# A change to a kernel

A Trainium2 kernel in raw Bass. Each change is traced through the code before it is run; then its result is given, and at the end why.

## The inputs

From the reference program:

~~~python
kernel_name = 'mk_xattn_ffn_d2_seqx_r8_ca89b7'
~~~

The reference program's inputs, by name, type and shape:

~~~text
x: float32 [64, 128, 128]
fside_BxSxS_0: float32 [64, 128, 128]
ctx_1024: float32 [64, 120, 128]
L0_xattn_Wq: float32 [128, 128]
L0_xattn_bq: float32 [128]
L0_xattn_Wk: float32 [128, 128]
L0_xattn_bk: float32 [128]
L0_xattn_Wv: float32 [128, 128]
L0_xattn_bv: float32 [128]
L0_xattn_Wp: float32 [128, 128]
L0_xattn_bp: float32 [128]
L0_ffn_wqkv: float32 [24, 128]
L0_ffn_w1: float32 [8, 704, 128]
L0_ffn_w2: float32 [8, 128, 352]
L1_xattn_W_q: float32 [128, 128]
L1_xattn_b_q: float32 [128]
L1_xattn_W_k: float32 [128, 128]
L1_xattn_b_k: float32 [128]
L1_xattn_W_v: float32 [128, 128]
L1_xattn_b_v: float32 [128]
L1_xattn_W_o: float32 [128, 128]
L1_xattn_b_o: float32 [128]
L1_ffn_Wg: float32 [8, 128]
L1_ffn_bg: float32 [8]
L1_ffn_W1: float32 [8, 64, 128]
L1_ffn_W2: float32 [8, 128, 64]
~~~

## The kernel

This version passes the check below. Parts that the changes do not touch are left out, as marked.

~~~python
import concourse.bass as bass
from concourse import mybir
from contextlib import ExitStack, contextmanager
import numpy as np
F32 = mybir.dt.float32
BF16 = mybir.dt.bfloat16
I32 = mybir.dt.int32
ACT = mybir.ActivationFunctionType
ALU = mybir.AluOpType
AX = mybir.AxisListType
B, S, D = 64, 128, 128
H, DH = 16, 8
SC = 120
E = 8
GB = 4
NG = B // GB
# ... lines 17 to 30 left out
    def sem(name):
        held.append(nc.alloc_semaphore(tag + name))
        return held[-1]
# ... lines 34 to 36 left out
class Group:
    def __init__(self, pair, par):
        self.pair, self.par = pair, par
    def __add__(self, k):
        t = self.par + k
        return Group(self.pair + t // 2 if t // 2 else self.pair, t % 2)
    @property
    def n(self):
        return self.pair * 2 + self.par
    @property
    def exists(self):
        return not isinstance(self.pair, int) or 0 <= self.n < NG
def wait(eng, sem, value):
    if isinstance(value, int) and value <= 0:
        return
    eng.wait_ge(sem, value)
def wait_apart(eng, sem, value, passed):
    if isinstance(value, int):
        return wait(eng, sem, value)
    eng.wait_ge(sem, value)
    eng.sem_inc(passed, 1)
# ... lines 58 to 60 left out
def attention_layer(nc, x_in, x_out, side_t_in, ctx_in, ctx_t_in, layer, consts, route, stacks, ys=None, expert_w=None):
    first = layer == 0
# ... lines 63 to 71 left out
    ident, ident_bf, wq, wk, wv, wo, bq, bk, bv_bc, bo_bc, half_neg = consts
    q_scr = nc.dram_tensor(tag + "q_rows", (2, 2, NPART, NPART, DH, H, 2, S), BF16, kind="Internal").ap()
    k_scr = nc.dram_tensor(tag + "k_rows", (2, 2, NPART, DH, H, 2, NK), BF16, kind="Internal").ap()
    NX = 6 if first else 7
# ... lines 76 to 124 left out
    with ExitStack() as c:
        sb = lambda name, shape, dt=F32: c.enter_context(nc.sbuf_tensor(tag + name, shape, dt))
        pb = lambda name, shape, dt=F32: c.enter_context(nc.psum_tensor(tag + name, shape, dt))
        sem = c.enter_context(phase_semaphores(nc, tag))
        two = lambda f: [f(0), f(1)]
        x_t = [sb(f"x{i}", [S, GB, D]) for i in range(NX)]
# ... lines 131 to 133 left out
        mv = sb("mv", [S, GB, 2])
        rstd = sb("rstd", [S, GB])
        xn = sb("xn", [S, GB, D])
# ... lines 137 to 154 left out
        out_t = two(lambda p: sb(f"out{p}", [S, GB, D]))
# ... lines 156 to 160 left out
        x_loaded = two(lambda p: sem(f"x_loaded{p}"))
        src_loaded = [sem(f"src_loaded{i}") for i in range(NS)]
        if first:
            ctx_loaded, ctx_T_loaded = two(lambda p: sem(f"ctx_loaded{p}")), two(lambda p: sem(f"ctx_T_loaded{p}"))
            ctx_cast = sem("ctx_cast")
        stored = two(lambda p: sem(f"stored{p}"))
        if not first:
            routed_added = [two(lambda p: sem(f"routed_added{p}{k}")) for k in range(TOP)]
# ... lines 169 to 172 left out
        aggregated, rstd_ready, normed = sem("aggregated"), sem("rstd_ready"), sem("normed")
        stats_ready, eps_added = sem("stats_ready"), sem("eps_added")
        misc_filled, misc_emptied = sem("misc_filled"), two(lambda p: sem(f"misc_emptied{p}"))
        q_split, k_split, v_ctx_ready = sem("q_split"), sem("k_split"), sem("v_ctx_ready")
        res_ready, split_step = sem("res_ready"), sem("split_step")
        q_cleared, first_split, steps = sem("q_cleared"), sem("first_split"), [0]
        passed = sem("passed")
        stack_filled = two(lambda p: sem(f"stack_filled{p}"))
# ... lines 181 to 194 left out
        def emptied(eng, gj, name, b=0):
            n = job_done(gj, name, b) - 1
            if n >= 0:
                eng.wait_ge(misc_emptied[n % 2], n // 2 + 1)
        if first:
            rt = Router(nc, c, route, sem, out_t, passed, emptied)
# ... lines 201 to 204 left out
        def _(sp):
            def load_x(gl):
                q = gl.par
                emptied(sp, gl + -NX, "OP")
                if not first:
                    wait(sp, routed_added[0][q], gl.pair * 16)
                sp.dma_start(x_t[gl.n % NX][:], x_in[gl.n]).then_inc(x_loaded[q], 16)
# ... lines 212 to 222 left out
            def load_expert_weights():
                sp.wait_ge(max_filled, NG * GB * MT_PER_B)
                sp.wait_ge(sc_filled, NG * UPS * len(CHUNKS))
                sp.dma_start(stacks.w1(), expert_w[0]).then_inc(route.w1_loaded, 16)
                sp.dma_start(stacks.w2(), expert_w[1]).then_inc(route.w2_loaded, 16)
            def zero_spare_rows():
                for k in range(E):
                    sp.dma_start(route.xs[SPARE + k * S:SPARE + (k + 1) * S], route.zeros[:, E + k]).then_inc(route.zeroed, 16)
            def zero_end_rows():
                sp.wait_ge(route.ends_ready, 1)
                for e in range(E):
                    row = sp.value_load(route.end_row[0:1, e:e + 1], min_val=e * REGION, max_val=e * REGION + TOKENS)
                    sp.dma_start(route.xs[bass.ds(row, S)], route.zeros[:, e]).then_inc(route.zeroed, 16)
            def step(g):
# ... lines 237 to 246 left out
                def scratch_free(gs, pr):
                    if gs.exists:
                        wait(sp, st_loaded[gs.par][pr], (gs.pair + 1) * 16 * 2 * NPART)
# ... lines 250 to 268 left out
                def store(gs):
                    emptied(sp, gs, "OP")
                    sp.dma_start(x_out[gs.n], out_t[gs.par][:]).then_inc(stored[gs.par], 16)
# ... lines 272 to 322 left out
            sp.wait_ge(stored[0], NG // 2 * 16)
            sp.wait_ge(stored[1], NG // 2 * 16)
        @block.gpsimd
        def _(pool):
# ... lines 327 to 337 left out
            def fill_rest(p):
                nc.gpsimd.memset(k_st[p][:].rearrange("r t h b s -> r (t h b s)").bitcast(I32), ONE_ONE).then_inc(stack_filled[p], 1)
                pool.wait_ge(stack_filled[p], 1)
            def add_routed(g4, k):
                if not g4.exists:
                    return
                if k == 0:
                    pool.wait_ge(x_loaded[g4.par], (g4.pair + 1) * 16)
                else:
                    pool.wait_ge(routed_added[0][g4.par], (g4.pair + 1) * 16)
                rows = bass.ts(g4.n * TOP + k, S * GB)
                pool.dma_start(x_t[g4.n % NX][:], ys[rows].rearrange("(s b) d -> s b d", b=GB),
                               accum_op=ALU.add).then_inc(routed_added[k][g4.par], 16)
            def step(g):
# ... lines 352 to 357 stand in the diff
                        pool.wait_ge(ctx_cast, g2.n + 1)
                        split([kf[:], ctx_T[g2.par][:]], k_parts, k_split, (g2.n - 1) * 4)
                    if g3.exists:
                        wait_apart(pool, aggregated, g3.n + 1, passed)
                        nc.gpsimd.tensor_scalar(rstd[:], mv[:, :, 1], EPS, None, ALU.add).then_inc(eps_added, 1)
                        wait_apart(pool, eps_added, g3.n + 1, passed)
                        nc.gpsimd.tensor_tensor(rstd[:], rstd[:], half_neg[:], ALU.pow).then_inc(rstd_ready, 1)
                    if g1.exists:
                        wait_apart(pool, pv_done, (g1.n - 1) * UPS, passed)
                        wait_apart(pool, ctx_loaded[g1.par], (g1.pair + 1) * 16, passed)
                        nc.gpsimd.tensor_copy(
                            v_t[1][g1.par][:, :, :, 0:DH],
                            ctx_t[g1.par][:].rearrange("s b (h d) -> s b h d", d=DH)).then_inc(v_ctx_ready, 1)
                    if later:
# ... lines 372 to 393 stand in the diff
                        for b in range(GB):
# ... lines 395 to 405 stand in the diff
                        nc.gpsimd.tensor_scalar(rstd[:], mv[:, :, 1], EPS, None, ALU.add).then_inc(eps_added, 1)
                        wait(pool, eps_added, g3.n + 1)
                        nc.gpsimd.tensor_tensor(rstd[:], rstd[:], half_neg[:], ALU.pow).then_inc(rstd_ready, 1)
                    if g3.n == 0:
                        deviation()
                    if later:
                        emptied(pool, g2, "QP")
# ... lines 413 to 418 left out
                        split([kf[:]], k_parts, k_split, (g3.n - 1) * 4)
                    if g3.exists and g3.n > 0:
                        deviation()
                    add_routed(g + 4, 1)
                    if g.exists:
                        pool.wait_ge(normed, g.n + 1)
                        r = x_t[g.n % NX]
# ... lines 426 to 433 stand in the diff
            if first:
                rt.scattering_done(pool)
        @block.scalar
        def _(act):
            def evac(g, k, job):
                _, _, name, b = job
                gj = g + job_group(*job)
                act.wait_ge(misc_filled, job_no(g, k) + 1)
                misc, bank_emptied = misc_banks[job_no(g, k) % 2], misc_emptied[job_no(g, k) % 2]
                n0 = KEYS[0]
                by_batch = lambda n: misc[:, 0:GB * n].rearrange("r (b s) -> r b s", b=GB)
# ... lines 445 to 455 left out
                elif name == "MT":
                    pr = b // 2
                    if (gj + -1).exists:
                        act.wait_ge(shift_loaded[(gj + -1).par][pr], ((gj + -1).pair + 1) * 32)
# ... lines 460 to 472 left out
            def cast_context(g2):
                act.wait_ge(ctx_T_loaded[g2.par], (g2.pair + 1) * 16)
# ... lines 475 to 511 left out
        def _(dve):
# ... lines 513 to 516 left out
            def clear_rest(p):
                nc.vector.memset(q_st[p][:].rearrange("r t h b s -> r (t h b s)").bitcast(I32), 0).then_inc(q_cleared, 1)
            def set_ones(p):
                nc.vector.memset(k_st[p][:].rearrange("r t h b s -> r (t h b s)").bitcast(I32), ONE_ONE).then_inc(stack_filled[p], 1)
# ... lines 521 to 526 left out
            def evac(g, k, job):
# ... lines 528 to 530 left out
                misc, bank_emptied = misc_banks[job_no(g, k) % 2], misc_emptied[job_no(g, k) % 2]
                if name == "XT":
                    nc.vector.tensor_copy(xnT[:], misc[:]).then_inc(bank_emptied, 1)
                elif name == "VP":
                    n = KEYS[0]
                    wait(dve, pv_done, (gj.n - 1) * UPS)
                    nc.vector.tensor_tensor(
# ... lines 538 to 540 left out
                        ALU.add).then_inc(bank_emptied, 1)
                elif name == "OB":
# ... lines 543 to 547 left out
                    nc.vector.tensor_tensor(att[:, b], o_v[:, :, 0:DH], rden[:].unsqueeze(2).to_broadcast([S, H, DH]),
                                            ALU.mult).then_inc(bank_emptied, 1)
                elif name == "AT":
                    nc.vector.tensor_copy(attT[:], misc[:]).then_inc(bank_emptied, 1)
                elif name == "OP":
                    dve.wait_ge(res_ready, gj.n + 1)
                    wait(dve, stored[gj.par], gj.pair * 16)
                    nc.vector.tensor_tensor(out_t[gj.par][:].rearrange("s b d -> s (b d)"), misc[:],
                                            x_t[gj.n % NX][:].rearrange("s b d -> s (b d)"), ALU.add).then_inc(bank_emptied, 1)
            def statistics(g3, part):
                if part == 0:
                    if first:
                        dve.wait_ge(x_loaded[g3.par], (g3.pair + 1) * 16)
                    else:
                        dve.wait_ge(routed_added[1][g3.par], (g3.pair + 1) * 16)
                    wait(dve, aggregated, g3.n)
                if part < 2:
                    for b in range(2 * part, 2 * part + 2):
                        nc.vector.bn_stats(stats[:, b], x_t[g3.n % NX][:, b]).then_inc(stats_ready, 1)
                else:
                    wait_apart(dve, stats_ready, (g3.n + 1) * GB, passed)
                    if first:
                        wait(dve, normed, g3.n)
                    for b in range(GB):
                        last = nc.vector.bn_aggr(mv[:, b], stats[:, b])
                    last.then_inc(aggregated, 1)
            def normalise(g3, part):
                if part == 0:
                    dve.wait_ge(rstd_ready, g3.n + 1)
                    wait(dve, misc_filled, job_done(g3 + -1, "XT"))
                for b in range(2 * part, 2 * part + 2):
                    last = nc.vector.tensor_scalar(xn[:, b], x_t[g3.n % NX][:, b], mv[:, b, 0:1], rstd[:, b:b + 1],
                                                   ALU.subtract, ALU.mult)
                if part == 1:
                    last.then_inc(normed, 1)
            if first:
                INPUT_STAGES = {
                    (0, 3): (statistics, 0), (1, 0): (statistics, 1), (1, 1): (statistics, 2),}
            else:
                INPUT_STAGES = {(2, 0): (statistics, 0), (2, 1): (statistics, 1), (3, 0): (statistics, 2),
# ... lines 588 to 613 left out
            def split_first_group(g0):
                if first:
                    emptied(dve, g0, "KP")
                    dve.wait_ge(ctx_cast, 1)
                    split_first([kf[:], ctx_T[0][:]], k_parts, k_split)
                emptied(dve, g0, "QP")
                dve.wait_ge(k_split, 1)
                split_first([qf[:]], q_parts, q_split)
            def split_first_keys(g0):
                emptied(dve, g0, "KP")
                split_first([kf[:]], k_parts, k_split)
            def between(g, u, k):
                if (u, k) in INPUT_STAGES and (g + 3).exists:
                    stage, part = INPUT_STAGES[u, k]
                    stage(g + 3, part)
                if first and (u, k) in ROUTE_STAGES:
# ... lines 630 to 635 stand in the diff
                    clear_rest(1)
                    set_ones(1)
                if not first and g.n == -3:
                    split_first_keys(g + 3)
                if not first and g.n == -2:
                    split_first_group(g + 2)
                for u in range(UPS):
                    for what, i in UNIT:
                        if what == "job":
                            for k, j in jobs_at(g, u, i, ON_DVE):
                                evac(g, k, j)
                        elif what == "max":
                            if g1.exists:
                                row_maxima(g1, u // 2, (u % 2) * MT_PER_U + i)
                            between(g, u, i)
                    if u % 4 == 3 and g1.exists:
                        shift_parts(g1, u // 4)
                    if first and (g.n, u) == (NG, 4):
                        for k in range(TOP):
                            rt.normalise(dve, nc.vector, g + -1, k)
                if first and g.n == -2:
                    split_first_group(g + 2)
            run_steps(dve, step, LAST_STEP)
            if first:
                rt.tile_table(dve)
        @block.tensor
        def _(pe):
            mm = nc.tensor.matmul
            def fill(g, k, job):
                _, _, name, b = job
                gj = g + job_group(*job)
                n = job_no(g, k)
                misc = misc_banks[n % 2]
                wait(pe, misc_emptied[n % 2], n // 2)
                if name in ("RX", "RQ", "RC"):
                    rt.fill(pe, gj, name, misc).then_inc(misc_filled, 1)
                    return
                if name == "XT":
                    pe.wait_ge(normed, gj.n + 1)
# ... lines 675 to 703 left out
            def scores(g, u, i):
# ... lines 705 to 707 left out
                if i == 0 and hf == 0 and b % 2 == 0:
                    pe.wait_ge(shift_loaded[p][b // 2], (g.pair + 1) * 32)
# ... lines 710 to 716 left out
            def max_tile(g, b, k):
                p = g.par
                i = mx_no(g, b, k)
                if k == 0 and b % 2 == 0:
                    pe.wait_ge(st_loaded[p][b // 2], (g.pair + 1) * 16 * 2 * NPART)
# ... lines 722 to 766 left out
def constants(nc, c, w_attn, b_attn, b_rows, wqkv_t, route):
    sb = lambda name, shape, dt=F32: c.enter_context(nc.sbuf_tensor("C_" + name, shape, dt))
    ident, ident_bf, half_neg = sb("ident", [128, 128]), sb("ident_bf", [128, 128], BF16), sb("half_neg", [S, GB])
    w, bias, bias_bc = sb("w", [D, 8, D]), sb("bias", [D, 4]), sb("bias_bc", [S, 4, D])
    route.ident, route.half_neg = ident, half_neg
    route.before, route.ones, route.wT = sb("before", [128, 128], BF16), sb("ones", [128, 128], BF16), sb("wT", [D, 3 * E])
    with ExitStack() as p:
        sem = p.enter_context(phase_semaphores(nc, "C_"))
# ... lines 775 to 777 left out
        def _(sp):
            sp.dma_start(bias[:], b_attn).then_inc(bias_loaded, 16)
            sp.dma_start(w[:], w_attn).then_inc(route.consts_loaded, 16)
            sp.dma_start(bias_bc[:], b_rows.unsqueeze(0).to_broadcast([S, 4, D])).then_inc(route.consts_loaded, 16)
            sp.dma_start(route.wT[:], wqkv_t).then_inc(route.consts_loaded, 16)
        @block.gpsimd
        def _(pool):
# ... lines 785 to 802 left out
            done(nc.gpsimd.iota(route.zeros[:, :, D + 1].bitcast(I32), pattern=[[S, 2 * E]], base=TOKENS * TOP,
                                channel_multiplier=1))
        @block.vector
        def _(dve):
            dve.wait_ge(made, 1)
            nc.vector.tensor_copy(ident_bf[:], ident[:])
            dve.wait_ge(bias_loaded, 16)
            for layer in range(2):
                nc.vector.tensor_scalar(bias[:, 2 * layer:2 * layer + 1], bias[:, 2 * layer:2 * layer + 1], float(DH) ** -0.5, None, ALU.mult)
    return [(ident, ident_bf, *(w[:, 4 * layer + i] for i in range(4)), bias[:, 2 * layer:2 * layer + 1],
             bias[:, 2 * layer + 1:2 * layer + 2], bias_bc[:, 2 * layer], bias_bc[:, 2 * layer + 1], half_neg) for layer in range(2)]
TOKENS = B * S
F = 352
# ... lines 816 to 821 stand in the diff
ROUTED_ROWS = SPARE + E * S
FC = (F + 127) // 128
FP = FC * 128
def loop_groups(eng, step):
    for n in range(-3, 2):
        step(Group(n // 2, n % 2))
    with eng.Fori(1, NG // 2 - 2) as pair:
        step(Group(pair, 0))
        step(Group(pair, 1))
    for n in range(NG - 4, NG + 2):
        step(Group(n // 2, n % 2))
class Router:
    def __init__(self, nc, c, route, sem, out_t, passed, emptied):
        self.nc, self.route = nc, route
        self.out_t, self.passed, self.emptied = out_t, passed, emptied
# ... lines 837 to 843 stand in the diff
        self.max, self.sum, self.weighted, self.logits = (sb(n, [S, GB, E]) for n in ("max", "sum", "weighted", "logits"))
        self.top, self.top_i = sb("top", [S, GB, 8]), sb("top_i", [S, GB, 8], mybir.dt.uint32)
        self.idx_f, self.gap, self.e2 = sb("idx_f", [S, GB, TOP]), sb("gap", [S, GB]), sb("e2", [S, GB])
        self.den, self.g0 = sb("den", [S, GB]), sb("g0", [S, GB])
        self.picked, self.picked_pos = sb("picked", [S, GB, TOP, E]), sb("picked_pos", [S, GB, TOP, E])
        self.hits = sb("hits", [S, GB, E], BF16)
        self.ranks, self.pos = sb("ranks", [S, GB + 1, E]), sb("pos", [S, GB, E])
# ... lines 851 to 860 stand in the diff
        ins.then_inc(self.order, 1)
    def after(self, dve, g, result):
        wait_apart(dve, self.order, g.n * len(self.CHAIN) + self.CHAIN.index(result) + 1, self.passed)
    def statistics(self, dve, g, part):
        if part == 0:
            self.emptied(dve, g, "OP")
            wait(dve, self.aggregated, g.n)
        if part < 2:
            for b in range(2 * part, 2 * part + 2):
# ... lines 870 to 886 stand in the diff
            q, k = self.qkv[:, :, 0:E], self.qkv[:, :, E:2 * E]
            self.emptied(dve, g, "RQ")
            self.made(v.tensor_tensor(self.products[:], q.unsqueeze(3).to_broadcast(full),
                                      k.unsqueeze(2).to_broadcast(full), ALU.mult))
        elif part == 1:
            self.after(dve, g, "products")
            self.made(v.tensor_reduce(self.max[:], self.products[:], AX.X, ALU.max))
        else:
            self.after(dve, g, "max")
            v.tensor_tensor(self.products[:], self.products[:], self.max[:].unsqueeze(3).to_broadcast(full),
                            ALU.subtract).then_inc(self.shifted, 1)
    def weigh(self, dve, g, part):
        v, full = self.nc.vector, [S, GB, E, E]
        if part == 0:
            wait_apart(dve, self.exp_ready, g.n + 1, self.passed)
# ... lines 902 to 904 left out
    def form_logits(self, dve, g, part):
# ... lines 906 to 918 left out
    def pick(self, dve, g, part):
        v, picks = self.nc.vector, [S, GB, TOP, E]
        if part == 0:
            self.after(dve, g, "top")
            v.tensor_tensor(self.gap[:], self.top[:, :, 1], self.top[:, :, 0], ALU.subtract).then_inc(self.gap_ready, 1)
# ... lines 924 to 932 left out
        else:
            self.after(dve, g, "picked")
            v.tensor_tensor(self.hits[:], self.picked[:, :, 0], self.picked[:, :, 1], ALU.add).then_inc(self.hits_ready, 1)
    def form_slots(self, dve, g, part):
        v, picks = self.nc.vector, [S, GB, TOP, E]
        if part == 0:
            wait_apart(dve, self.e2_ready, g.n + 1, self.passed)
            v.tensor_scalar(self.den[:], self.e2[:], 1.0, None, ALU.add)
            self.emptied(dve, g, "RC")
            self.made(v.tensor_tensor(self.pos[:], self.ranks[:, 0:GB],
                                      self.route.count[:].unsqueeze(1).to_broadcast([S, GB, E]), ALU.add))
        elif part == 1:
            self.after(dve, g, "pos")
            v.tensor_tensor(self.route.count[:], self.route.count[:], self.ranks[:, GB], ALU.add)
            v.reciprocal(self.g0[:], self.den[:])
            self.made(v.tensor_tensor(self.picked_pos[:], self.picked[:], self.pos[:].unsqueeze(2).to_broadcast(picks), ALU.mult))
        elif part == 2:
            self.after(dve, g, "picked_pos")
# ... lines 951 to 960 stand in the diff
        links = [0]
        def link(ins):
            links[0] += 1
            ins.then_inc(r.table_order, 1)
            dve.wait_ge(r.table_order, links[0])
        dve.wait_ge(self.order, NG * len(self.CHAIN))
        v.tensor_copy(r.end_row[:], r.count[0:1]).then_inc(r.ends_ready, 1)
        link(v.tensor_tensor(r.nf[:], r.count[:], r.region0[:], ALU.subtract))
        link(v.tensor_scalar(r.ni[:], r.nf[:], float(S - 1), None, ALU.add))
# ... lines 970 to 972 left out
        for e in range(1, E):
            link(v.tensor_tensor(r.te[:, e:e + 1], r.te[:, e - 1:e], r.ntf[:, e:e + 1], ALU.add))
# ... lines 975 to 983 left out
    def take(self, act, g, name, misc):
        if name == "RX":
            return self.nc.scalar.copy(self.xnT[:], misc[:])
        if name == "RQ":
            return self.nc.scalar.copy(self.qkv[:].rearrange("s b e -> s (b e)"), misc[:, 0:GB * 3 * E])
        return self.nc.scalar.copy(self.ranks[:].rearrange("s b e -> s (b e)"), misc[:, 0:(GB + 1) * E])
    def exponents(self, act, g):
        act.wait_ge(self.shifted, g.n + 1)
        self.nc.scalar.activation(self.exps[:], self.products[:], ACT.Exp).then_inc(self.exp_ready, 1)
    def gap_exponent(self, act, g):
        act.wait_ge(self.gap_ready, g.n + 1)
        self.nc.scalar.activation(self.e2[:], self.gap[:], ACT.Exp).then_inc(self.e2_ready, 1)
    def fill(self, pe, g, name, misc):
        mm = self.nc.tensor.matmul
# ... lines 998 to 1004 stand in the diff
                last = mm(misc[:, b * 3 * E:(b + 1) * 3 * E], self.xnT[:, b * S:(b + 1) * S], self.route.wT[:],
                          start=True, stop=True)
        else:
            pe.wait_ge(self.hits_ready, g.n + 1)
            hits = self.hits[:].rearrange("s b e -> s (b e)")
            for b in range(GB + 1):
                for earlier in range(b):
                    last = mm(misc[:, b * E:(b + 1) * E], self.route.ones[:], hits[:, earlier * E:(earlier + 1) * E],
                              start=(earlier == 0), stop=(b == GB and earlier == b - 1))
                if b < GB:
                    last = mm(misc[:, b * E:(b + 1) * E], self.route.before[:], hits[:, b * E:(b + 1) * E],
# ... lines 1016 to 1040 stand in the diff
    (6, 3): (1, Router.form_products, 0), (7, 1): (1, Router.form_products, 1), (7, 3): (1, Router.form_products, 2),
}
class Stacks:
    def __init__(self, nc, c):
        two = lambda name, columns: [c.enter_context(nc.sbuf_tensor(f"{name}{p}", [128, columns], BF16)) for p in range(2)]
        self.q, self.k = two("stack_q", 4 * H * S), two("stack_k", 4 * H * (S + SC))
    def of_queries(self, p):
# ... lines 1048 to 1056 left out
        sb = lambda name, shape, dt=F32: c.enter_context(nc.sbuf_tensor("route_" + name, shape, dt))
        sem = c.enter_context(phase_semaphores(nc, "route_"))
        self.consts_loaded, self.w1_loaded, self.w2_loaded = sem("consts_loaded"), sem("w1_loaded"), sem("w2_loaded")
        self.zeroed, self.ends_ready, self.table_order = sem("zeroed"), sem("ends_ready"), sem("table_order")
        self.xs = xs
        self.count, self.region0 = sb("count", [S, E]), sb("region0", [S, E])
        self.iota_e, self.iota_ei = sb("iota_e", [S, E]), sb("iota_ei", [S, E], I32)
        self.row_i = sb("row_i", [S, TOP, GB], I32)
# ... lines 1065 to 1071 left out
def expert_tiles(nc, ys, route, stacks):
    xs, tile_row, tile_expert = route.xs, route.tile_row, route.tile_expert
    with ExitStack() as c:
        sb = lambda name, shape, dt=F32: c.enter_context(nc.sbuf_tensor("M_" + name, shape, dt))
        pb = lambda name, shape, dt=F32: c.enter_context(nc.psum_tensor("M_" + name, shape, dt))
        sem = c.enter_context(phase_semaphores(nc, "M_"))
        two = lambda f: [f(0), f(1)]
        ident = route.ident
        W1, W2 = 2 * FP, FC * D
        w1_all, w2_all = stacks.w1(), stacks.w2()
        NX, NY, NW, PIECES = 6, 4, 3, 16
        w1 = [sb(f"w1_{i}", [D, W1]) for i in range(NW)]
        w2 = [sb(f"w2_{i}", [128, W2]) for i in range(NW)]
        x_t = [sb(f"x{i}", [S, ROW]) for i in range(NX)]
# ... lines 1086 to 1091 left out
        x_loaded = [sem(f"x_loaded{i}") for i in range(NX)]
# ... lines 1093 to 1106 left out
        def _(sp):
            sp.wait_ge(route.zeroed, 2 * E * 16)
            def step(t):
                tl = t + 3
                if has(tl):
                    if has(tl - NX):
                        sp.wait_ge(y_stored[(tl - NX) % NY], ((tl - NX) // NY + 1) * 16)
                    r = row_of(sp, tl)
                    sp.dma_start(x_t[tl % NX][:], xs[bass.ds(r, S)]).then_inc(x_loaded[tl % NX], 16)
            run(step)
        @block.gpsimd
        def _(pool):
            pool.wait_ge(route.w2_loaded, 16)
            def step(t):
                tw, ts = t + 2, t - 1
                if has(tw):
                    e_w = expert_of(pool, tw)
                    wait(pool, y_done, tw - NW + 1)
                    nc.gpsimd.tensor_copy(w2[tw % NW][:], w2_all[:, bass.ds(e_w * W2, W2)]).then_inc(w2_ready, 1)
                if has(ts):
                    pool.wait_ge(y_ready, ts + 1)
                    token_row = x_t[ts % NX][:, D + 1:D + 2].bitcast(mybir.dt.uint32)
                    nc.gpsimd.indirect_dma_start(
                        out=ys, out_offset=bass.IndirectOffsetOnAxis(ap=token_row, axis=0),
                        in_=y_t[ts % NY][:], in_offset=None).then_inc(y_stored[ts % NY], 16)
# ... lines 1132 to 1135 left out
        def _(pe):
            def step(t):
                tx, th, ty = t + 2, t + 1, t
                if has(tx):
                    p = tx % 2
                    pe.wait_ge(x_loaded[tx % NX], (tx // NX + 1) * 16)
                    wait(pe, xT_ready, tx - 1)
                    nc.tensor.transpose(ps_x[p][:, 0:S], x_t[tx % NX][:, 0:D], ident[:]).then_inc(x_turned, 1)
# ... lines 1144 to 1164 left out
        def _(act):
            act.wait_ge(route.w1_loaded, 16)
            def step(t):
                tw, th = t + 3, t + 1
                if has(tw):
                    e_w = expert_of(act, tw)
                    wait(act, g_done, tw - NW + 1)
                    nc.scalar.copy(w1[tw % NW][:], w1_all[:, bass.ds(e_w * W1, W1)]).then_inc(w1_ready, 1)
# ... lines 1173 to 1179 left out
        def _(dve):
# ... lines 1181 to 1186 left out
            def step(t):
# ... lines 1188 to 1193 left out
                if has(th):
# ... lines 1195 to 1198 left out
                    nc.vector.tensor_tensor(hT[p][:], act_a[p][:], ps_g[p][:, 0:FC * S], ALU.mult).then_inc(hT_ready, 1)
                if 0 <= t - PIECES < PIECES:
                    prepare_stacks(t - PIECES)
                if has(ty):
# ... lines 1203 to 1205 left out
                    nc.vector.tensor_scalar(y_t[ty % NY][:], ps_y[p][:, 0:D], x_t[ty % NX][:, D:D + 1], None,
                                            ALU.mult).then_inc(y_ready, 1)
            run(step)
R = 64
ER = E * R
SCALING = 2.0
def adapter_layer(nc, x_v, o_v, wg_t, bg, W1_t, W2_t):
    with ExitStack() as c:
        sb = lambda name, shape, dt=F32: c.enter_context(nc.sbuf_tensor("F_" + name, shape, dt))
        pb = lambda name, shape, dt=F32: c.enter_context(nc.psum_tensor("F_" + name, shape, dt))
        sem = c.enter_context(phase_semaphores(nc, "F_"))
        two = lambda f: [f(0), f(1)]
        ident, half_neg, euler = sb("ident", [128, 128]), sb("half_neg", [S, GB]), sb("euler", [S, GB])
# ... lines 1219 to 1221 left out
        x_t = two(lambda p: sb(f"x{p}", [S, GB, D]))
        res_t = two(lambda p: sb(f"res{p}", [S, GB, D]))
        stats, mv, rstd, xn = sb("stats", [S, GB, 6]), sb("mv", [S, GB, 2]), sb("rstd", [S, GB]), sb("xn", [S, GB, D])
# ... lines 1225 to 1227 left out
        diff, e2, den, gates = sb("diff", [S, GB]), sb("e2", [S, GB]), sb("den", [S, GB]), sb("gates", [S, GB, TOP])
# ... lines 1229 to 1232 left out
        out_t = two(lambda p: sb(f"out{p}", [S, GB, D]))
# ... lines 1234 to 1236 left out
        passed, order = sem("passed"), sem("order")
        x_loaded, res_loaded, stored = (two(lambda p: sem(f"{n}{p}")) for n in ("x_loaded", "res_loaded", "stored"))
# ... lines 1239 to 1248 left out
        def _(sp):
            def load_weights():
                sp.dma_start(wgT[:], wg_t).then_inc(loaded, 16)
                sp.dma_start(bg_bc[:], bg.unsqueeze(0).to_broadcast([S, E])).then_inc(loaded, 16)
                sp.dma_start(w1T[:], W1_t).then_inc(loaded, 16)
                sp.dma_start(w2T[:], W2_t).then_inc(loaded, 16)
            def step(g):
                g3, gm = g + 3, g + -1
                if g3.exists:
                    wait_apart(sp, normed, g3.n - 1, passed)
                    sp.dma_start(x_t[g3.par][:], x_v[g3.n]).then_inc(x_loaded[g3.par], 16)
# ... lines 1260 to 1264 left out
                if gm.exists:
                    wait_apart(sp, summed, (gm.n + 1) * GB, passed)
                    sp.dma_start(o_v[gm.n], out_t[gm.par][:]).then_inc(stored[gm.par], 16)
            loop_groups(sp, step)
            for p in range(2):
                sp.wait_ge(stored[p], NG // 2 * 16)
        @block.gpsimd
        def _(pool):
            nc.gpsimd.memset(half_neg[:], -0.5).then_inc(cleared, 1)
            pool.wait_ge(cleared, 1)
            nc.gpsimd.memset(ident[:], 0.0).then_inc(cleared, 1)
# ... lines 1276 to 1281 left out
            nc.gpsimd.memset(euler[:], float(np.e)).then_inc(cleared, 1)
            pool.wait_ge(cleared, 4)
            def step(g):
                g1, g2 = g + 1, g + 2
                if g2.exists:
                    wait_apart(pool, aggregated, g2.n + 1, passed)
                    nc.gpsimd.tensor_scalar(rstd[:], mv[:, :, 1], EPS, None, ALU.add).then_inc(eps_added, 1)
                    wait_apart(pool, eps_added, g2.n + 1, passed)
                    nc.gpsimd.tensor_tensor(rstd[:], rstd[:], half_neg[:], ALU.pow).then_inc(rstd_ready, 1)
                if g1.exists:
                    wait_apart(pool, gap_ready, g1.n + 1, passed)
                    nc.gpsimd.tensor_tensor(e2[:], euler[:], diff[:], ALU.pow).then_inc(e2_ready, 1)
            loop_groups(pool, step)
        @block.tensor
        def _(pe):
            pe.wait_ge(made, 1)
            def step(g):
                g1 = g + 1
                for b in range(GB):
                    if b == 0 and g1.exists:
                        pe.wait_ge(normed, g1.n + 1)
# ... lines 1303 to 1306 left out
                    if b == 1 and g1.exists:
# ... lines 1308 to 1310 left out
                        wait(pe, gap_ready, g1.n)
# ... lines 1312 to 1357 left out
        def _(dve):
            v_ = nc.vector
            dve.wait_ge(made, 2)
            def step(g):
                g1, g2 = g + 1, g + 2
                links = [0]
                def link(ins):
                    links[0] += 1
                    ins.then_inc(order, 1)
                    wait_apart(dve, order, g1.n * ORDER + links[0], passed)
# ... lines 1368 to 1421 left out
def encoder(nc, a, out):
    x1, x3 = (nc.dram_tensor(n, (NG, S, GB, D), F32, kind="Internal").ap() for n in ("x1", "x3"))
    xs = nc.dram_tensor("routed_in", (ROUTED_ROWS, ROW), F32, kind="Internal").ap()
    ys = nc.dram_tensor("routed_out", (TOKENS * TOP + 2 * E * S, D), F32, kind="Internal").ap()
    with ExitStack() as c:
        route, stacks = Route(nc, c, xs), Stacks(nc, c)
# ... lines 1428 to 1469 left out
~~~

## The check

Each version is built for the chip and then run in the instruction-level simulator with its race detector on. The run must end, and the outputs must be finite and agree with the reference within bounds. A version can fail by a data race, a semaphore race, a deadlock, NaN or inf, wrong values, a read of memory that it has not written, or a refusal by the build. The simulator fills memory that was never written with NaN and refuses most reads of bytes that still belong to an earlier tile.

## Change 1, to the kernel above

~~~diff
--- before.py
+++ after.py
@@ -352,6 +352,8 @@
                 g1, g2, g3 = g + 1, g + 2, g + 3
                 later = g2.exists and g2.n > 0
                 if first:
+                    if (g + -4).exists:
+                        rt.scatter(pool, g + -4, 1)
                     if later:
                         wait_apart(pool, q_split, g2.n, passed)
                         emptied(pool, g2, "KP")
@@ -372,22 +374,12 @@
                         emptied(pool, g2, "QP")
                         wait_apart(pool, k_split, g2.n + (1 if KP_FIRST else 0), passed)
                         split([qf[:]], q_parts, q_split, (g2.n - 1) * 4 + (2 if KP_FIRST else 0))
-                    late = g.n < NG
+                    if (g + -1).exists:
+                        rt.deviation(pool, g + -1)
+                        if g.n < NG:
+                            rt.normalise(pool, nc.gpsimd, g + -1, 0)
                     if g.n <= NG and (g + -3).exists:
                         rt.scatter(pool, g + -3, 0)
-                    if g.n == NG:
-                        rt.scatter(pool, g + -3, 1)
-                    if g.exists:
-                        pool.wait_ge(normed, g.n + 1)
-                        r = x_t[g.n % NX]
-                        nc.gpsimd.tensor_tensor(r[:], r[:], bo_bc[:].unsqueeze(1).to_broadcast([S, GB, D]),
-                                                ALU.add).then_inc(res_ready, 1)
-                    if (g + -1).exists:
-                        rt.deviation(pool, g + -1)
-                    if (g + -1).exists and late:
-                        rt.normalise(pool, nc.gpsimd, g + -1, 0)
-                    if late and (g + -3).exists:
-                        rt.scatter(pool, g + -3, 1)
                     if g3.exists:
                         pool.wait_ge(rstd_ready, g3.n + 1)
                         wait(pool, misc_filled, job_done(g2, "XT"))
@@ -395,11 +387,17 @@
                             last = nc.gpsimd.tensor_scalar(xn[:, b], x_t[g3.n % NX][:, b], mv[:, b, 0:1], rstd[:, b:b + 1],
                                                            ALU.subtract, ALU.mult)
                         last.then_inc(normed, 1)
-                    if (g + -2).exists and g.n >= NG:
+                    if g.exists:
+                        pool.wait_ge(normed, g.n + 1)
+                        r = x_t[g.n % NX]
+                        nc.gpsimd.tensor_tensor(r[:], r[:], bo_bc[:].unsqueeze(1).to_broadcast([S, GB, D]),
+                                                ALU.add).then_inc(res_ready, 1)
+                    if g.n == NG:
+                        rt.scatter(pool, g + -2, 0)
+                    if g.n == NG + 1:
+                        rt.scatter(pool, g + -3, 1)
                         for k in range(TOP):
                             rt.scatter(pool, g + -2, k)
-                    if (g + -1).exists and late:
-                        rt.normalise(pool, nc.gpsimd, g + -1, 1)
                 else:
                     def deviation():
                         wait(pool, aggregated, g3.n + 1)
@@ -426,8 +424,8 @@
                         nc.gpsimd.tensor_tensor(r[:], r[:], bo_bc[:].unsqueeze(1).to_broadcast([S, GB, D]),
                                                 ALU.add).then_inc(res_ready, 1)
             if first:
-                for p in range(2):
-                    nc.gpsimd.memset(rt.xn[p][:, :, :, D:ROW], 0.0)
+                for rows in rt.xn:
+                    nc.gpsimd.memset(rows[:, :, D:ROW], 0.0)
                 fill_rest(0)
                 pool.wait_ge(route.consts_loaded, 48)
             run_steps(pool, step, LAST_STEP)
@@ -630,6 +628,8 @@
                     behind, stage, part = ROUTE_STAGES[u, k]
                     if (g + -behind).exists:
                         stage(rt, dve, g + -behind, part)
+                if first and (g.n, u, k) == (NG + 1, 2, 1):
+                    rt.regate(dve, g + -3, 0)
             def step(g):
                 g1 = g + 1
                 if first and g.n == -1:
@@ -816,6 +816,8 @@
 TOP = 2
 REGION = TOKENS + S
 ROW = D + 4
+RING = 3
+GATE_COLUMNS = 2
 TILES = TOKENS * TOP // S + E - 1
 TILE_COLUMNS = (TILES + S - 1) // S
 SPARE = E * REGION
@@ -837,7 +839,8 @@
         sb = lambda name, shape, dt=F32: c.enter_context(nc.sbuf_tensor("R_" + name, shape, dt))
         two = lambda f: [f(0), f(1)]
         self.stats, self.mv, self.rstd = sb("stats", [S, GB, 6]), sb("mv", [S, GB, 2]), sb("rstd", [S, GB])
-        self.xn = two(lambda p: sb(f"xn{p}", [S, TOP, GB, ROW]))
+        self.xn = [sb(f"xn{i}", [S, GB, ROW]) for i in range(RING)]
+        self.second = two(lambda p: sb(f"second{p}", [S, GB, 2]))
         self.xnT, self.qkv = sb("xnT", [D, GB * S]), sb("qkv", [S, GB, 3 * E])
         self.products = sb("products", [S, GB, E, E])
         self.exps = sb("exps", [S, GB, E, E])
@@ -851,10 +854,15 @@
         self.slot_f = sb("slot_f", [S, GB, TOP])
         self.slot = two(lambda p: sb(f"slot{p}", [S, GB, TOP], mybir.dt.uint32))
         (self.stats_ready, self.aggregated, self.eps_added, self.rstd_ready, self.normed, self.shifted, self.exp_ready,
-         self.gap_ready, self.e2_ready, self.hits_ready, self.slot_ready, self.order, self.copied) = (sem("R_" + n) for n in (
-             "stats_ready", "aggregated", "eps_added", "rstd_ready", "normed", "shifted", "exp_ready", "gap_ready",
-             "e2_ready", "hits_ready", "slot_ready", "order", "copied"))
-        self.scattered = two(lambda p: two(lambda k: sem(f"R_scattered{p}{k}")))
+         self.gap_ready, self.e2_ready, self.hits_ready, self.slot_ready, self.order, self.copied, self.regated) = (
+             sem("R_" + n) for n in (
+                 "stats_ready", "aggregated", "eps_added", "rstd_ready", "normed", "shifted", "exp_ready", "gap_ready",
+                 "e2_ready", "hits_ready", "slot_ready", "order", "copied", "regated"))
+        self.scattered = [two(lambda k: sem(f"R_scattered{i}{k}")) for i in range(RING)]
+    def rows(self, g, k):
+        return (g.n + 1) % RING if k and g.n == NG - 1 else g.n % RING
+    def scatters_of(self, i, k, before):
+        return sum(self.rows(Group(n // 2, n % 2), k) == i for n in range(before)) * GB * 16
     CHAIN = ("products", "max", "weighted", "reciprocals", "logits", "top", "top_index", "index", "picked",
              "pos", "picked_pos", "slots")
     def made(self, ins):
@@ -870,17 +878,22 @@
                 self.nc.vector.bn_stats(self.stats[:, b], self.out_t[g.par][:, b]).then_inc(self.stats_ready, 1)
         else:
             wait_apart(dve, self.stats_ready, (g.n + 1) * GB, self.passed)
-            wait(dve, self.copied, g.n)
+            wait(dve, self.normed, g.n)
             for b in range(GB):
                 last = self.nc.vector.bn_aggr(self.mv[:, b], self.stats[:, b])
             last.then_inc(self.aggregated, 1)
     def normalise(self, eng, vec, g, k):
         eng.wait_ge(self.rstd_ready, g.n + 1)
-        wait(eng, self.scattered[g.par][k], g.pair * GB * 16)
+        i = self.rows(g, k)
+        wait(eng, self.scattered[i][1], self.scatters_of(i, 1, g.n))
         for b in range(GB):
-            last = vec.tensor_scalar(self.xn[g.par][:, k, b, 0:D], self.out_t[g.par][:, b], self.mv[:, b, 0:1],
+            last = vec.tensor_scalar(self.xn[i][:, b, 0:D], self.out_t[g.par][:, b], self.mv[:, b, 0:1],
                                      self.rstd[:, b:b + 1], ALU.subtract, ALU.mult)
         last.then_inc(self.copied if k else self.normed, 1)
+    def regate(self, dve, g, part):
+        i = self.rows(g, 0)
+        dve.wait_ge(self.scattered[i][0], self.scatters_of(i, 0, g.n + 1))
+        self.nc.vector.tensor_copy(self.xn[i][:, :, D:D + GATE_COLUMNS], self.second[g.par][:]).then_inc(self.regated, 1)
     def form_products(self, dve, g, part):
         v, full = self.nc.vector, [S, GB, E, E]
         if part == 0:
@@ -951,10 +964,12 @@
             self.made(v.tensor_reduce(self.slot_f[:], self.picked_pos[:], AX.X, ALU.add))
         else:
             self.after(dve, g, "slots")
-            v.tensor_copy(self.xn[g.par][:, 0, :, D], self.g0[:])
-            v.tensor_tensor(self.xn[g.par][:, 1, :, D], self.e2[:], self.g0[:], ALU.mult)
-            v.tensor_scalar(self.xn[g.par][:, :, :, D + 1].bitcast(I32), self.route.row_i[:], float(g.n * TOP * GB * S),
-                            None, ALU.add)
+            second = self.xn[self.rows(g, 1)][:, :, D:D + GATE_COLUMNS] if g.n == NG - 1 else self.second[g.par][:]
+            first = self.xn[self.rows(g, 0)][:, :, D:D + GATE_COLUMNS]
+            v.tensor_copy(first[:, :, 0], self.g0[:])
+            v.tensor_tensor(second[:, :, 0], self.e2[:], self.g0[:], ALU.mult)
+            for k, columns in enumerate((first, second)):
+                v.tensor_scalar(columns[:, :, 1].bitcast(I32), self.route.row_i[:, k], float(g.n * TOP * GB * S), None, ALU.add)
             v.tensor_copy(self.slot[g.par][:], self.slot_f[:]).then_inc(self.slot_ready, 1)
     def tile_table(self, dve):
         v, r = self.nc.vector, self.route
@@ -998,7 +1013,7 @@
         if name == "RX":
             pe.wait_ge(self.normed, g.n + 1)
             for b in range(GB):
-                last = self.nc.tensor.transpose(misc[:, b * S:(b + 1) * S], self.xn[g.par][:, 0, b, 0:D], self.route.ident[:])
+                last = self.nc.tensor.transpose(misc[:, b * S:(b + 1) * S], self.xn[self.rows(g, 0)][:, b, 0:D], self.route.ident[:])
         elif name == "RQ":
             self.emptied(pe, g, "RX")
             for b in range(GB):
@@ -1016,25 +1031,30 @@
                               start=(b == 0), stop=True)
         return last
     def deviation(self, pool, g):
-        wait(pool, self.copied, g.n)
+        wait(pool, self.normed, g.n)
         wait_apart(pool, self.aggregated, g.n + 1, self.passed)
         self.nc.gpsimd.tensor_scalar(self.rstd[:], self.mv[:, :, 1], EPS, None, ALU.add).then_inc(self.eps_added, 1)
         wait_apart(pool, self.eps_added, g.n + 1, self.passed)
         self.nc.gpsimd.tensor_tensor(self.rstd[:], self.rstd[:], self.route.half_neg[:], ALU.pow).then_inc(self.rstd_ready, 1)
     def scatter(self, pool, g, k):
         pool.wait_ge(self.slot_ready, g.n + 1)
-        pool.wait_ge(self.copied, g.n + 1)
+        pool.wait_ge(self.normed, g.n + 1)
+        if k and g.n == NG - 1:
+            pool.wait_ge(self.copied, 1)
+        elif k:
+            pool.wait_ge(self.regated, g.n + 1)
+        i = self.rows(g, k)
         for b in range(GB):
             self.nc.gpsimd.indirect_dma_start(
                 out=self.route.xs, out_offset=bass.IndirectOffsetOnAxis(ap=self.slot[g.par][:, b, k:k + 1], axis=0),
-                in_=self.xn[g.par][:, k, b], in_offset=None).then_inc(self.scattered[g.par][k], 16)
+                in_=self.xn[i][:, b], in_offset=None).then_inc(self.scattered[i][k], 16)
     def scattering_done(self, pool):
-        for p in range(2):
+        for i in range(RING):
             for k in range(TOP):
-                pool.wait_ge(self.scattered[p][k], NG // 2 * GB * 16)
+                pool.wait_ge(self.scattered[i][k], self.scatters_of(i, k, NG))
 ROUTE_STAGES = {
     (0, 1): (2, Router.weigh, 0), (0, 3): (2, Router.weigh, 1), (1, 0): (2, Router.form_logits, 0),
-    (1, 2): (2, Router.form_logits, 1), (2, 0): (2, Router.form_logits, 2), (2, 2): (2, Router.pick, 0),
+    (1, 1): (4, Router.regate, 0), (1, 2): (2, Router.form_logits, 1), (2, 0): (2, Router.form_logits, 2), (2, 2): (2, Router.pick, 0),
     (2, 3): (2, Router.pick, 1), (3, 0): (2, Router.pick, 2), (3, 1): (1, Router.statistics, 0),
     (3, 2): (1, Router.statistics, 1), (3, 3): (1, Router.statistics, 2), (4, 0): (2, Router.form_slots, 0),
     (4, 2): (2, Router.form_slots, 1), (5, 0): (2, Router.form_slots, 2), (5, 1): (2, Router.form_slots, 3),
~~~

### Trace

1. Hunks in order.
- Pool `step`: `rt.scatter(pool, g + -4, 1)` now opens the step. Router deviation and normalise move up, the residual add moves down, and the tail cases for `NG` and `NG + 1` are rewritten.
- Pool start: the memset of columns `D:ROW` runs over three `rt.xn` buffers.
- DVE `between`: an extra `rt.regate(dve, g + -3, 0)` at `(NG + 1, 2, 1)`.
- Constants: `RING = 3`, `GATE_COLUMNS = 2`.
- Router buffers: `xn` becomes three `[S, GB, ROW]`, `second` is two `[S, GB, 2]`. Semaphore `regated` is new and `scattered` is indexed `[ring][k]`. Helpers `rows` and `scatters_of` are new.
- Router statistics and deviation wait on `normed` in place of `copied`. `normalise` waits on `scattered[i][1]`. `regate` is new.
- `form_slots` part 3 writes gates and rows into `xn` and `second`. The RX transpose reads the ring. `scatter` and `scattering_done` get new waits. `ROUTE_STAGES` gains `(1, 1): (4, Router.regate, 0)`.

2. Pool schedule. `NG = B // GB` = 64 // 4 = 16, so groups are 0 to 15. Normalise with k = 0 for group n runs on Pool at step n + 1 for n ≤ 14. Scatter (n, 0) runs at step n + 3, for n ≤ 13 by `g.n <= NG`. At step 16 `rt.scatter(pool, g + -2, 0)` adds (14, 0). Scatter (n, 1) runs at step n + 4 for n ≤ 13, so (12, 1) is at step 16 and (13, 1) at step 17. Step 17 then issues (14, 1), (15, 0) and (15, 1). Each pair appears once if step 17 is the last; the value of `LAST_STEP` is left out.

3. Regate schedule. `(1, 1): (4, Router.regate, 0)` handles group g − 4: group 0 at step 4, group 8 at step 12, group 12 at step 16, group 13 at step 17. The extra line at (17, 2, 1) handles 14. After DVE step 16 at (1, 1), `regated` is 13. Scatter (n, 1) needs `regated` ≥ n + 1, which is the right count.

4. Are the first trips of the ring sound? Group 0 uses slot 0. Scatter (0, 0) goes out at step 3 and brings `scattered[0][0]` to 64. At step 4 regate waits `scatters_of(0, 0, 1)` = 64, then overwrites columns `D:D+2` from `second[0]`. Scatter (0, 1) waits `regated` ≥ 1. Normalise (3, 0), also at step 4 and later on Pool, waits `scattered[0][1]` ≥ `scatters_of(0, 1, 3)` = 64, which the scatter just issued supplies. The DMA completion count is waited at its full value.

5. A middle trip, step 10: scatter (6, 1) waits `regated` ≥ 7, supplied by DVE step 10 at (1, 1). Normalise (9, 0) uses slot 0 and waits groups 0, 3, 6 = 192 on `scattered[0][1]`. All are issued by then. Does Pool's opening wait starve DVE before (1, 1)? DVE's printed stages there are `statistics` of g + 3, whose `wait(dve, normed, g3.n)` is met by Pool step g − 1, and stages of g − 2. The job placement is left out, so nothing more is claimed about it.

6. The last group. `rows` returns `(g.n + 1) % RING if k and g.n == NG - 1`, so (15, 0) uses slot 0 and (15, 1) uses 16 % 3 = 1. Slot 1 previously holds group 13, since 13 % 3 = 1. Both copies are written by unchanged DVE code: `if first and (g.n, u) == (NG, 4): for k in range(TOP): rt.normalise(dve, nc.vector, g + -1, k)`. This is DVE step 16, after u = 4.

7. For k = 0 there, the wait is `scattered[0][1]` ≥ `scatters_of(0, 1, 15)`: groups 0, 3, 6, 9, 12, so 5 · 64 = 320. Scatter (12, 1) opens Pool step 16 and needs `regated` ≥ 13, reached at DVE (16, 1, 1). That is ahead of u = 4, so this wait can be met.

8. For k = 1 the wait is `scattered[1][1]` ≥ `scatters_of(1, 1, 15)`: groups 1, 4, 7, 10, 13, again 320. Without group 13 the count stops at 256. Could (13, 1) be issued earlier than step 17? At step 16 the printed Pool code issues (12, 1), (13, 0) and (14, 0) only. Moreover `scatter` itself does `pool.wait_ge(self.regated, g.n + 1)`, meaning 14 for group 13. The fourteenth increment comes only from DVE step 17 at (1, 1).

9. The cycle is therefore DVE (16, 4) waiting for DMA (13, 1), which waits for Pool, which waits for `regated` = 14, which only DVE (17, 1, 1) gives. DVE issues in program order and is stopped at step 16. The value is a Python int above 0, so `wait` does emit `wait_ge`. Running Pool ahead does not help, because its own scatter is blocked on DVE.

10. Other places. `scattering_done` counts: slot 1 with k = 1 expects groups 1, 4, 7, 10, 13, 15 = 384, which matches the planned issues. The memset covers `D:ROW` of all three ring buffers, so the two unused columns are initialised. For groups 0 to 13 `second[par]` is written at (5, 1) and read by regate at (1, 1) two steps later, before its next overwrite. `copied` is incremented once, by (15, 1), which agrees with `wait_ge(self.copied, 1)`.

11. Is `slot[par]` safe? At step g, (5, 1), DVE writes the slots of g − 2 over those of g − 4, while DMA (g − 4, 1) from the same step reads them. `form_slots` has no direct wait on that scatter. Pool waits for it in `normalise(g + -1, 0)` before incrementing `normed`. Whether a misc job carries that `normed` to DVE before (5, 1) depends on the omitted job table, so this stays a possible race only.

12. Is the new work legal? `regate` is a DVE copy of fp32 `[S, GB, 2]` within SBUF. Row indices are written through `.bitcast(I32)`, as before, and regate copies their bits as fp32. The Trainium skill, in "VectorE: DVE Perf Modes", gives the engine fp32 internal compute; nothing printed shows a bit change for an fp32-to-fp32 copy. The ring holds 3 · 4 · 132 · 4 = 6336 bytes against 8448 before, so space shrinks.

13. Weighing. The cycle in steps 8 and 9 holds on every schedule, and its waits are all in printed lines. The slot race is conditional on lines left out. The forecast is a hang at DVE step 16, with `scattered[1][1]` stuck at 256 against 320.

Verdict before the run: it deadlocks (chance of passing: 4 in 100).

### Result

The version failed with a data race.

~~~text
RaceCondition: Single-core race (core 0)
WRITE(R_slot0) without proper synchronization with prior op READ(R_slot0) that updates L0_R_scattered01 to 16, but this WRITE only waited on L0_R_scattered01 >= 0.
Prior Instruction I-1098 :  PL DMACopy out=[dt.float32@routed_in_set:[[132, 67584], [1, 132]]] in=[dt.float32@R_xn0_set:[[528, 128], [1, 132]], dt.uint32@R_slot0_set+1:[[8, 128], [1, 1]], R[Pool_last_index_1096]] queue=qPoolDynamic mode=Copy oob_is_err=True cce_op=AluOpType.bypass single_packet=False ant_dge_precooked=False  update:S[L0_R_scattered01]+=16
Current Instruction I-4823 : DVE TensorCopy out=[dt.uint32@R_slot0_set:[[8, 128], [1, 8]]] in=[dt.float32@R_slot_f_set:[[8, 128], [1, 8]]]  update:S[L0_R_slot_ready]++1
~~~

## Trying a fix

Step 11 found it: Pool's group 0, k = 1 DMA reads R_slot0 and raises scattered01 to 16; DVE's group 2 copy overwrites R_slot0 having waited for 0. form_slots needs that completion count. The cycle of steps 8 and 9, still hidden, needs the last copy moved too.

~~~diff
--- before.py
+++ after.py
@@ -631,4 +631,5 @@
                 if first and (g.n, u, k) == (NG + 1, 2, 1):
                     rt.regate(dve, g + -3, 0)
+                    rt.normalise(dve, nc.vector, g + -2, 1)
             def step(g):
                 g1 = g + 1
@@ -652,6 +653,5 @@
                         shift_parts(g1, u // 4)
                     if first and (g.n, u) == (NG, 4):
-                        for k in range(TOP):
-                            rt.normalise(dve, nc.vector, g + -1, k)
+                        rt.normalise(dve, nc.vector, g + -1, 0)
                 if first and g.n == -2:
                     split_first_group(g + 2)
@@ -971,4 +971,7 @@
             for k, columns in enumerate((first, second)):
                 v.tensor_scalar(columns[:, :, 1].bitcast(I32), self.route.row_i[:, k], float(g.n * TOP * GB * S), None, ALU.add)
+            previous = g + -2
+            i = self.rows(previous, 1)
+            wait(dve, self.scattered[i][1], self.scatters_of(i, 1, previous.n + 1))
             v.tensor_copy(self.slot[g.par][:], self.slot_f[:]).then_inc(self.slot_ready, 1)
     def tile_table(self, dve):
~~~

The DVE wait covers all k = 1 reads of the slot; regate already waits for the k = 0 reads. Pool issues that scatter at the opening of the same step, after regate at (1, 1), so no cycle follows. The copy for (15, 1) now follows regate of 13, and its 320 can arrive. The main risks are left-out job order, another hidden race, and the fp32 copy of index bits. Chance of passing: 82 in 100.

The patched version passed the check.

The pass confirms that both patched places together end the race and let the run finish; neither was run alone, and no chip ran it. It cures the race: DVE overwrites `slot` only after the k = 1 offset reads completed. It gives up an overlap, since DVE now holds at (5, 1) for DMAs issued in the same step. Three `slot` buffers indexed by `g.n % RING` would be another place.

## Why change 1 failed

With no drain or barrier between, a compute engine's write needs a wait, direct or carried by another engine's count, from which the completion of every DMA that still reads those bytes follows. Before the change, scatter (0, 1) went out at step 3; `normalise` of group 2 with k = 1 waited for it, and DVE's `wait(dve, self.copied, g.n)` at step 4 carried that wait. With `normed` ≥ 3 in its place, the wait is met before Pool's wait for `scattered[0][1]` ≥ 64, which stands in front of the fourth increment.

The second rule: an engine may not wait for a DMA whose issue needs a later increment of that same engine. The copy of (15, 1) had to follow `regate` of group 13.

A chip is exposed to the race too: the Trainium skill, in "DMA: Bandwidth & Descriptors", makes the full completion count the ordering available. Overwritten offsets could send rows elsewhere (not run).

The trace in hindsight. Step 11 named the right buffer, DMA and write, then left them as "a possible race only"; step 13 ranked the hang first because it holds on every schedule. Numbers were never put in: the printed router wait at step 4 asks for `normed` ≥ 3, and the increment that carries the DMA wait is the fourth. `form_slots` had no wait on `scattered`, and `form_products`, which waits for "RQ", stands at (6, 3), after (5, 1). Comparing the deleted `copied` wait with its replacement would have shown the lost cover. The order of events also counted: the race stands at step 4, the hang at step 16.

The cycle of steps 8 and 9 recounts correctly. It was not run by itself, since the race came first. The patched version lacks it: k = 1 for group 15 moves to `(NG + 1, 2, 1)`, behind `regate` of 13 at (1, 1), and only k = 0 stays at step 16.

To carry over. When a DMA is issued later, or a wait that covered it is replaced, check every buffer it reads, its offset table included, and put numbers into the wait that now stands before the first reuse of each.
